# A change to a kernel

A Trainium2 kernel in raw Bass. Each change is traced through the code before it is run; then its result is given, and at the end why.

## The inputs

From the reference program:

~~~python
kernel_name = 'mk_flamingo_gated_d4_seqx_r8_4c2d30'
~~~

The reference program's inputs, by name, type and shape:

~~~text
x: float32 [16, 56, 256]
ctx_512: float32 [16, 1500, 64]
g_xattn: float32 [4]
g_ffn: float32 [4]
L0_xattn_Wq: float32 [256, 256]
L0_xattn_Wkv_expand: float32 [512, 64]
L0_xattn_Wout: float32 [256, 256]
L0_ffn_router_weight: float32 [64, 256]
L0_ffn_router_bias: float32 [64]
L0_ffn_expert_bias: float32 [64, 256]
L1_xattn_Wq: float32 [2048, 256]
L1_xattn_w_kc_q: float32 [16, 128, 192]
L1_xattn_w_kc_kv: float32 [16, 128, 64]
L1_xattn_W_qr: float32 [16, 192, 64]
L1_xattn_W_kr: float32 [16, 64, 64]
L1_xattn_Wo: float32 [256, 2048]
L1_ffn_w_gate: float32 [1024, 256]
L1_ffn_w_up: float32 [1024, 256]
L1_ffn_w_down: float32 [256, 1024]
L2_xattn_Wq: float32 [2048, 256]
L2_xattn_w_kc_q: float32 [16, 128, 192]
L2_xattn_w_kc_kv: float32 [16, 128, 64]
L2_xattn_W_qr: float32 [16, 192, 64]
L2_xattn_W_kr: float32 [16, 64, 64]
L2_xattn_Wo: float32 [256, 2048]
L2_ffn_SU_ug: float32 [256]
L2_ffn_SU_dp: float32 [1024]
L2_ffn_Wscale_ug: float32 [2048]
L2_ffn_Wscale_dp: float32 [256]
L2_ffn_W_up: float32 [1024, 256]
L2_ffn_W_gate: float32 [1024, 256]
L2_ffn_W_down: float32 [256, 1024]
L3_xattn_Wq: float32 [256, 256]
L3_xattn_Wkv_expand: float32 [512, 64]
L3_xattn_Wout: float32 [256, 256]
L3_ffn_router_w: float32 [8, 256]
L3_ffn_w_gate_up: float32 [8, 256, 1024]
L3_ffn_w_down: float32 [8, 512, 256]
L3_ffn_shared_gate_up: float32 [256, 1024]
L3_ffn_shared_down: float32 [512, 256]
~~~

## The kernel

This version passes the check below. Parts that the changes do not touch are left out, as marked.

~~~python
from contextlib import ExitStack
import numpy as np
import concourse.bass as bass
from concourse import mybir
F32 = mybir.dt.float32
F32R = mybir.dt.float32r
BF16 = mybir.dt.bfloat16
ACT = mybir.ActivationFunctionType
ALU = mybir.AluOpType
X = mybir.AxisListType.X
B, S, C = 16, 56, 256
T = B * S
TP = 2 * S
NT = T // TP
HALF = T // 2
CC = C // 128
LK, DC = 1500, 64
NH = 16
HP = NH // 2
HD = C // NH
SK = 64
KT, KP = 12, 125
DQ = 192
# ... lines 24 to 26 left out
SLOT_TILES = (T - NE) // 128 + NE
# ... lines 28 to 31 left out
def constants():
    def tables(length, dim):
# ... lines 34 to 36 left out
    def hadamard(n):
        h = np.ones((1, 1), np.float32)
        while h.shape[0] < n:
            h = np.block([[h, h], [h, -h]])
        return np.ascontiguousarray(h, np.float32)
# ... lines 42 to 47 stand in the diff
    turned = np.where(i < DQ // 2, 1, -1).astype(np.float32) * sin[:, (i + DQ // 2) % DQ]
    c["rope_q"] = np.ascontiguousarray(
        np.stack([cos[:, i], turned])[:, :, :3 * 128].reshape(2, S, 3, 128).transpose(3, 0, 2, 1)).astype(np.float32)
# ... lines 51 to 60 left out
        self.eng, self.sem, self.n = eng, sem, 0
# ... lines 62 to 65 left out
class Alloc:
    def __init__(self, nc, ctx, stage):
        self.nc, self.ctx, self.stage = nc, ctx, stage
    def sb(self, name, shape, dt=F32):
        return self.ctx.enter_context(self.nc.sbuf_tensor(f"{self.stage}_{name}", shape, dt))
    def ps(self, name, shape, dt=F32):
        return self.ctx.enter_context(self.nc.psum_tensor(f"{self.stage}_{name}", shape, dt))
    def sem(self, name):
        s = self.nc.alloc_semaphore(f"{self.stage}_{name}")
        USED.append(s)
        return s
# ... lines 77 to 81 left out
class Norm:
    def __init__(self, nc, a, g, turned=None):
# ... lines 84 to 89 left out
        self.turned = turned or a.ps("ln_turned", [128, 2, 512])
# ... lines 91 to 96 left out
        self.xnT_ready = a.sem("ln_xnT_ready")
    def vector(self, dve):
# ... lines 99 to 105 left out
        dve.reciprocal(self.rstd[:, :], self.std[:, :]).then_inc(self.scale_ready, 1)
# ... lines 107 to 113 left out
    def scalar(self, act):
        g = self.g
        act.wait_ge(self.mv_ready, NT)
        act.activation(self.std[:, :], self.mv[:, :, 1], ACT.Sqrt, bias=g.eps[0:TP, 0:1]).then_inc(self.std_ready, 1)
        for t in range(NT):
            act.wait_ge(self.turned_ready, t + 1)
            act.copy(g.xnT[:, :, t * TP:(t + 1) * TP],
                     self.turned[:, t % 2, 0:2 * TP].rearrange("p (c n) -> p c n", c=CC)).then_inc(self.xnT_ready, 1)
# ... lines 122 to 134 left out
        came = a.sem("came")
# ... lines 136 to 140 left out
            def _(sp):
                sp.dma_start(g.x[:, :, :], d["x"].rearrange("(t p) c -> p t c", p=TP)).then_inc(came, 16)
                sp.dma_start(g.ident[:, :], d["ident"]).then_inc(came, 16)
                sp.dma_start(raw[:, 0:4], d["g_xattn"].partition_broadcast(128)).then_inc(came, 16)
                sp.dma_start(raw[:, 4:8], d["g_ffn"].partition_broadcast(128)).then_inc(came, 16)
            @block.vector
            def _(dve):
                dve.memset(g.eps[:, :], EPS).then_inc(set_, 1)
            @block.scalar
            def _(act):
                act.wait_ge(came, 64)
                act.activation(g.gates[:, :], raw[:, :], ACT.Tanh).then_inc(done, 1)
# ... lines 153 to 158 left out
            def _(sp):
                sp.dma_start(out.rearrange("(t p) c -> p t c", p=TP), g.x[:, :, :]).then_inc(stored, 16)
                sp.wait_ge(stored, 16)
def causal_attention(nc, g, d, layer, magnitudes=None, ahead=None):
    gate = g.gates[0:TP, layer:layer + 1]
    NP = B // 2
    with ExitStack() as ctx:
        a = Alloc(nc, ctx, f"xattn{layer}")
        wq = a.sb("wq", [128, CC, C])
# ... lines 168 to 185 left out
        norm = Norm(nc, a, g)
# ... lines 187 to 189 left out
        ps_y = a.ps("ps_y", [128, 512])
        came = a.sem("came")
        zeroed = a.sem("zeroed")
        prod = a.sem("prod")
        taken = a.sem("taken")
        keys_ready = a.sem("keys_ready")
        scores_done = a.sem("scores_done")
# ... lines 197 to 200 left out
        turned = a.sem("turned")
# ... lines 202 to 208 left out
        with nc.Block() as block:
# ... lines 210 to 348 left out
            def _(dve):
# ... lines 350 to 367 left out
                def normalise(p):
# ... lines 369 to 375 left out
                def add(p):
# ... lines 377 to 387 left out
def top8_ffn(nc, g, d):
    E = 64
    gate = g.gates[0:TP, 4:5]
    with ExitStack() as ctx:
# ... lines 392 to 403 left out
        norm = Norm(nc, a, g)
        ps_l = a.ps("ps_l", [128, 512])
        ps_t = a.ps("ps_t", [128, 2, 512])
        ps_y = a.ps("ps_y", [128, 2, 512])
        came = a.sem("came")
# ... lines 409 to 412 left out
        turned = a.sem("turned")
# ... lines 414 to 417 left out
        with nc.Block() as block:
            @block.sync
            def _(sp):
                sp.dma_start(rw[:, :, :], d["L0_rw"].rearrange("(c p) n -> p c n", p=128)).then_inc(came, 16)
                sp.dma_start(bias[:, :], d["L0_rb"].partition_broadcast(TP)).then_inc(came, 16)
                sp.dma_start(eb[:, :], d["L0_eb"]).then_inc(came, 16)
            @block.tensor
            def _(pe):
                norm.tensor(pe)
                pe.wait_ge(came, 48)
                for t in range(NT):
                    pe.wait_ge(norm.xnT_ready, t + 1)
# ... lines 430 to 434 left out
                for t in range(NT):
                    if t >= 2:
                        pe.wait_ge(wT_ready, t - 1)
                    pe.transpose(ps_t[0:E, t % 2, 0:TP], e[:, t, :], g.ident[0:TP, 0:TP]).then_inc(turned, 1)
# ... lines 439 to 441 left out
                    pe.matmul(ps_y[0:TP, t % 2, 0:C], wT[:, t, :], eb[:, :], start=True, stop=True).then_inc(y_done, 1)
            @block.scalar
            def _(act):
                norm.scalar(act)
                act.wait_ge(shifted, 1)
                act.activation(e[:, :, :], e[:, :, :], ACT.Exp).then_inc(exp_done, 1)
                for t in range(NT):
                    act.wait_ge(turned, t + 1)
                    act.copy(wT[:, t, :], ps_t[0:E, t % 2, 0:TP]).then_inc(wT_ready, 1)
            @block.vector
            def _(dve):
# ... lines 453 to 460 left out
                dve.tensor_tensor(e[:, :, :], e[:, :, :], wide(mx[:, :]), ALU.subtract).then_inc(shifted, 1)
# ... lines 462 to 471 left out
                for t in range(NT):
# ... lines 473 to 477 left out
                    step(dve.scalar_tensor_tensor(out=g.x[:, t, :], in0=y[:, t, :], scalar=gate, in1=g.x[:, t, :],
                                                  op0=ALU.mult, op1=ALU.add))
# ... lines 480 to 487 stand in the diff
            pe.wait_ge(f["taken"], j - 1)
        for e in range(2):
            last = pe.matmul(f["ps"][64 * e:64 * e + 64, j % 2, 0:C], wkv[:, 2 * j + e, :], wo[:, 2 * j + e, :],
                             start=True, stop=True)
        last.then_inc(f["folded"], 1)
def out_weights_scalar(act, f, fold):
    for j in range(HP):
        act.wait_ge(f["folded"], j + 1)
        act.copy(fold[:, j, :], f["ps"][:, j % 2, 0:C]).then_inc(f["taken"], 1)
def queries_plain(nc, g, d, q, fold):
    IC = DQ // 2
    with ExitStack() as ctx:
# ... lines 500 to 560 stand in the diff
                    for h in range(2):
                        if n >= 2:
# ... lines 563 to 565 left out
                                             start=(c == 0), stop=(c == CC - 1))
                        last.then_inc(q_done, 1)
# ... lines 568 to 584 stand in the diff
                    act.copy(q[:, j, h * HALF:(h + 1) * HALF], ps_q[:, n % 2, 0:HALF]).then_inc(q_taken, 1)
            @block.vector
            def _(dve):
                norm.vector(dve)
def queries_roped(nc, g, d, q, fold):
    with ExitStack() as ctx:
# ... lines 591 to 598 stand in the diff
        G = a.sb("G", [128, CC, NH * DQ])
# ... lines 600 to 616 stand in the diff
                sp.dma_start(wkv[:, :, :], d["L2_wkv"].rearrange("k (h n) -> k h n", h=NH)).then_inc(came_o, 16)
# ... lines 618 to 648 stand in the diff
                        pe.wait_ge(u_ready, 2 * n - 2)
                    for c in range(CC):
                        at = (3 * j + t) * 128
# ... lines 652 to 663 left out
                for n in range(6 * HP + 1):
                    if n < 6 * HP:
                        wide(n)
                    if n >= 1:
# ... lines 668 to 694 stand in the diff
                        dve.wait_ge(u_used, n - 1)
                    for v in range(2):
# ... lines 697 to 699 left out
                                          ALU.mult).then_inc(u_ready, 1)
def latent_attention(nc, g, d, layer, q):
# ... lines 702 to 708 stand in the diff
        raw = [a.sb(f"raw{u}", [KP, KT, DC]) for u in range(2)]
# ... lines 710 to 716 stand in the diff
        qB = [a.sb(f"qB{u}", [128, G8], F32R) for u in range(2)]
        w = [a.sb(f"w{u}", [KP, G8]) for u in range(2)]
        mx = a.sb("mx", [128, 2, QTL])
        osb = a.sb("osb", [128, G8])
        rec = a.sb("rec", [64, G8])
        psW = a.ps("psW", [128, 3, 512])
# ... lines 723 to 732 stand in the diff
            body(0, 0)
            body(1, 1)
            with eng.Fori(1, B // 2 - 1) as i:
                body(2 * i, 0)
                body(2 * i + 1, 1)
            body(B - 2, 0)
            body(B - 1, 1)
        with nc.Block() as block:
# ... lines 741 to 761 stand in the diff
                    for lo, hi in ((0, 32), (32, 0)):
                        last = pool.tensor_tensor(turned_half[:, :, lo:lo + 32], raw[u][:, :, hi:hi + 32],
                                                  rope[:, 1, :, lo:lo + 32], ALU.mult)
# ... lines 765 to 781 stand in the diff
                        pe.wait_ge(max_ready, b * QTL + j)
                    for m in range(3):
# ... lines 784 to 786 left out
                def turn_maxima(b, u):
                    pe.wait_ge(max_ready, b * QTL + QTL)
# ... lines 789 to 792 left out
                def scores(b, u, t):
                    if t == 0:
                        pe.wait_ge(row_ready, b + 1)
                        pe.wait_ge(kB_ready, b + 1)
                        pe.wait_ge(qB_ready, b + 1)
                    wait_from(pe, exp_done, b * KT + t)
                    at = slice(t * KP, (t + 1) * KP)
# ... lines 800 to 802 left out
                    last.then_inc(scores_done, 1)
                def attend(b, u, t):
# ... lines 805 to 810 stand in the diff
                                         start=(t == 0), stop=(t == KT - 1))
                    if t == KT - 1:
                        last.then_inc(av_done, 1)
                def batch(b, u):
                    ahead = not (isinstance(b, int) and b == B - 1)
                    for t in range(KT):
                        scores(b, u, t)
                        if t >= 1:
# ... lines 819 to 831 stand in the diff
                each_batch(pe, batch)
# ... lines 833 to 858 stand in the diff
                    act.activation(w[t % 2][:, :].rearrange("p (h n) -> p h n", h=2), psS[0:KP, :, 0:GH],
                                   ACT.Exp).then_inc(exp_done, 1)
                def batch(b, u):
                    ahead = not (isinstance(b, int) and b == B - 1)
                    for t in range(KT):
# ... lines 864 to 898 stand in the diff
                        hi = qA[u][e * 64:e * 64 + 64, :].rearrange("p (j e s) -> p j e s", e=2, s=S)[:, :, e, :]
# ... lines 900 to 951 stand in the diff
        a = Alloc(nc, ctx, f"out{layer}")
        ps = a.ps("ps", [128, 2, 512])
        y_done, x_done = a.sem("y_done"), a.sem("x_done")
        with nc.Block() as block:
            @block.tensor
            def _(pe):
                for t in range(NT):
                    if t >= 2:
                        pe.wait_ge(x_done, t - 1)
                    for j in range(HP):
                        last = pe.matmul(ps[0:TP, t % 2, 0:C], q[:, j, t * TP:(t + 1) * TP], fold[:, j, :],
                                         start=(j == 0), stop=(j == HP - 1))
                    last.then_inc(y_done, 1)
            @block.vector
            def _(dve):
                for t in range(NT):
                    dve.wait_ge(y_done, t + 1)
                    dve.scalar_tensor_tensor(out=g.x[:, t, :], in0=ps[0:TP, t % 2, 0:C], scalar=gate, in1=g.x[:, t, :],
                                             op0=ALU.mult, op1=ALU.add).then_inc(x_done, 1)
# ... lines 971 to 978 left out
def butterflies(eng, step, v, w):
    src, dst = v, w
    for h in (4, 2, 1):
        pick = lambda t, k: t.rearrange("p (a u h) n -> p u a h n", u=2, h=h)[:, k, :, :, :]
# ... lines 983 to 985 left out
        src, dst = dst, src
    return src
def ternary_ffn(nc, g, d):
    gate = g.gates[0:TP, 5:6]
    NF = FF // 128
    with ExitStack() as ctx:
# ... lines 992 to 1016 left out
        ps_y = a.ps("ps_y", [128, 2, 512])
        norm = Norm(nc, a, g, ps_t)
        came, came_w = a.sem("came"), a.sem("came_w")
# ... lines 1020 to 1024 left out
        with nc.Block() as block:
            @block.sync
            def _(sp):
                sp.dma_start(wf[:, 0, :].rearrange("p (c n) -> p c n", c=CC), d["L1_gate"].rearrange("(c p) n -> p c n", p=128)).then_inc(came_w, 16)
                sp.dma_start(wf[:, 1, :].rearrange("p (c n) -> p c n", c=CC), d["L1_up"].rearrange("(c p) n -> p c n", p=128)).then_inc(came_w, 16)
                sp.dma_start(wf[:, 2, :].rearrange("p (c n) -> p c n", c=NF), d["L1_down"].rearrange("(c p) n -> p c n", p=128)).then_inc(came_w, 16)
                sp.dma_start(had256[:, :, :], d["had256"].rearrange("(c p) n -> p c n", p=128)).then_inc(came, 16)
                sp.dma_start(had128[:, :], d["had128"]).then_inc(came, 16)
                sp.dma_start(part[:, :], d["lanes"]).then_inc(came, 16)
            @block.gpsimd
            def _(pool):
                pool.memset(onesm[:, :], 1.0).then_inc(ready, 1)
                pool.tensor_copy(identb[:, :], g.ident[:, :]).then_inc(ready, 1)
# ... lines 1038 to 1131 left out
            def _(dve):
# ... lines 1133 to 1172 left out
                def quantise(t):
                    at = slice(t, t + 1)
# ... lines 1175 to 1184 left out
                def add(t):
# ... lines 1186 to 1216 left out
        ps_g = a.ps("ps_g", [128, 2, 512])
        ps_d = a.ps("ps_d", [128, 2, 512])
        norm = Norm(nc, a, g)
        came = a.sem("came")
# ... lines 1221 to 1225 left out
            def _(sp):
                chunks = lambda v: v.rearrange("(c p) n -> p c n", p=128)
                for dst, src in ((wd[:, :, :], chunks(d["L2_down"])), (had128[:, :], d["had128"]), (had256[:, :, :], chunks(d["had256"])),
                                 (su_ug[:, :], d["L2_su_ug"]), (su_dp[:, :], d["L2_su_dp"]), (sc_ug[:, :], d["L2_sc_ug"]),
                                 (sc_dp[:, :], d["L2_sc_dp"].partition_broadcast(128)),
                                 (wu[:, :, :], chunks(d["L2_up"])), (wg[:, :, :], chunks(d["L2_gate"]))):
                    sp.dma_start(dst, src).then_inc(came, 16)
            @block.gpsimd
            def _(pool):
                pool.wait_ge(came, 144)
                got = butterflies(pool, Chain(pool, pool_chain), wd[:, :, :], wd2[:, :, :])
                pool.memset(s[:, :, :], 0.0).then_inc(wd_ready, 1)
# ... lines 1238 to 1319 left out
def experts_ffn(nc, g, d):
    F4 = F3 // 128
    gate = g.gates[0:TP, 7:8]
    with ExitStack() as ctx:
# ... lines 1324 to 1326 left out
        before = a.sb("before", [TP, TP])
        numbers = a.sb("numbers", [1, SLOT_TILES])
        ones = a.sb("ones", [TP, TP])
# ... lines 1330 to 1332 left out
        first = a.sb("first", [TP, NT])
# ... lines 1334 to 1347 left out
        rows = a.sb("rows", [128, SLOT_TILES, C])
# ... lines 1349 to 1351 left out
        norm = Norm(nc, a, g)
        ps_d = a.ps("ps_d", [128, 2, 512])
        ps_u = a.ps("ps_u", [128, 2, 512])
        ps_g = a.ps("ps_g", [128, 2, 512])
# ... lines 1356 to 1359 left out
            a.sem(n) for n in ("came", "shared_came", "wdn_came", "cleared", "zero_stored", "l_done", "top_ready", "sg_ready",
                               "xs_ready", "own_ready", "places_done", "slots_ready", "scattered", "first_came", "rest_came",
                               "g_done", "u_done", "s_ready", "h_ready", "turned", "xT_ready", "gate_done", "up_done", "silu_done",
                               "inner_ready", "inner_turned", "innerT_ready", "down_done", "y_ready", "y_stored", "o_done", "x_done", "dve_chain"))
# ... lines 1364 to 1368 left out
        with nc.Block() as block:
# ... lines 1370 to 1521 left out
            def _(dve):
# ... lines 1523 to 1585 left out
                for t in range(NT):
                    dve.wait_ge(o_done, t + 1)
                    dve.scalar_tensor_tensor(out=g.x[:, t, :], in0=ps_d[0:TP, t % 2, 0:C], scalar=gate, in1=g.x[:, t, :],
                                             op0=ALU.mult, op1=ALU.add).then_inc(x_done, 1)
                for t in range(NT):
                    dve.wait_ge(gathered[t], 16)
                    dve.wait_ge(x_done, t + 1)
                    dve.scalar_tensor_tensor(out=g.x[:, t, :], in0=g.xn[:, t, :], scalar=gate, in1=g.x[:, t, :],
                                             op0=ALU.mult, op1=ALU.add).then_inc(x_done, 1)
# ... lines 1595 to 1603 left out
        g.ident = a.sb("ident", [128, 128])
# ... lines 1605 to 1623 left out
def layouts(i):
    f = lambda v: np.ascontiguousarray(v)
    r = {"x": f(i["x"].reshape(T, C)), "g_xattn": f(i["g_xattn"].reshape(1, 4)), "g_ffn": f(i["g_ffn"].reshape(1, 4))}
    first = i["ctx_512"][:, :SK].transpose(2, 0, 1)
    r["ctx_first"] = f(np.stack([first, first], 2).reshape(DC, B * 2 * SK))
    for n in (0, 3):
        r[f"L{n}_wq"] = f(i[f"L{n}_xattn_Wq"].T)
        r[f"L{n}_kv"] = f(i[f"L{n}_xattn_Wkv_expand"].T)
        r[f"L{n}_wo"] = f(i[f"L{n}_xattn_Wout"].T)
# ... lines 1633 to 1638 stand in the diff
        r[f"L{n}_wq"] = f(w["Wq"].reshape(NH, HK, C).transpose(1, 0, 2).reshape(HK, NH * C))
        r[f"L{n}_wkrT"] = f(w["W_kr"].transpose(2, 0, 1).reshape(64, NH * DC))
        r[f"L{n}_wkv"] = f(w["w_kc_kv"].transpose(1, 0, 2).reshape(HK, NH * DC))
        r[f"L{n}_wo"] = f(w["Wo"].reshape(C, NH, HK).transpose(2, 1, 0).reshape(HK, NH * C))
        wqrT = w["W_qr"].transpose(2, 0, 1)
# ... lines 1644 to 1646 left out
        else:
            half = DQ // 2
            turned = np.concatenate([wqrT[:, :, half:], wqrT[:, :, :half]], 2)
# ... lines 1650 to 1673 left out
~~~

## The check

Each version is built for the chip and then run in the instruction-level simulator with its race detector on. The run must end, and the outputs must be finite and agree with the reference within bounds. A version can fail by a data race, a semaphore race, a deadlock, NaN or inf, wrong values, a read of memory that it has not written, or a refusal by the build. The simulator fills memory that was never written with NaN and refuses most reads of bytes that still belong to an earlier tile.

## Change 1, to the kernel above

~~~diff
--- before.py
+++ after.py
@@ -42,6 +42,8 @@
     c = {"ident": np.eye(128, dtype=np.float32), "had256": hadamard(256), "had128": hadamard(128)}
     cos, sin = tables(LK, DC)
     signed = np.concatenate([-sin[:, :DC // 2], sin[:, DC // 2:]], 1)
+    c["rope_kT"] = np.ascontiguousarray(
+        np.concatenate([cos.T, signed.T]).reshape(2 * DC, KP, KT).transpose(0, 2, 1).reshape(2 * DC, LK))
     c["rope_k"] = np.stack([cos, signed]).reshape(2, KP, KT * DC)
     cos, sin = tables(S, DQ)
     i = np.arange(QT * 128) % DQ
@@ -480,8 +482,8 @@
 def wait_from(eng, sem, value):
     if not (isinstance(value, int) and value <= 0):
         eng.wait_ge(sem, value)
-def latent_outputs(a):
-    return dict(ps=a.ps("ps_fold", [128, 2, 512]), folded=a.sem("folded"), taken=a.sem("folded_taken"))
+def latent_outputs(a, norm):
+    return dict(ps=norm.turned, folded=a.sem("folded"), taken=a.sem("folded_taken"))
 def out_weights_tensor(pe, f, wkv, wo):
     for j in range(HP):
         if j >= 2:
@@ -500,61 +502,80 @@
         a = Alloc(nc, ctx, "q1")
         wq = a.sb("wq", [128, NH, C])
         wcqT = a.sb("wcqT", [IC, 2, NH, HK])
-        wqrT = a.sb("wqrT", [64, NH, DQ])
-        wkrT = a.sb("wkrT", [64, NH, DC])
+        wqrT = a.sb("wqrT", [128, HP, DQ])
+        wkrT = a.sb("wkrT", [128, HP, 2, DC])
         wkv = a.sb("wkv", [128, NH, DC])
         wo = a.sb("wo", [128, NH, C])
         z = a.sb("z", [IC, 2, 2, 2, DC])
-        y = a.sb("y", [128, 2, 2, DC])
+        y = a.sb("y", [128, 2, 2, 2, DC])
         aw = a.sb("a", [128, HP, CC, 2, DC])
         norm = Norm(nc, a, g)
-        f = latent_outputs(a)
-        ps_z = a.ps("ps_z", [128, 512])
-        ps_y = a.ps("ps_y", [128, 512])
+        f = latent_outputs(a, norm)
+        ps_z = a.ps("ps_z", [128, 2, 512])
+        ps_y = a.ps("ps_y", [128, 2, 512])
         ps_q = a.ps("ps_q", [128, 2, 512])
-        came, came_o = a.sem("came"), a.sem("came_o")
+        zeroed, came_r, came, came_o = a.sem("zeroed"), a.sem("came_r"), a.sem("came"), a.sem("came_o")
         z_done, z_ready, y_done, y_ready, a_done, a_ready, q_done, q_taken = (
             a.sem(n) for n in ("z_done", "z_ready", "y_done", "y_ready", "a_done", "a_ready", "q_done", "q_taken"))
         with nc.Block() as block:
             @block.sync
             def _(sp):
-                sp.dma_start(wqrT[:, :, :], d["L1_wqrT"].rearrange("r (h i) -> r h i", h=NH)).then_inc(came, 16)
-                sp.dma_start(wkrT[:, :, :], d["L1_wkrT"].rearrange("r (h e) -> r h e", h=NH)).then_inc(came, 16)
+                for e in range(2):
+                    sp.dma_start(wqrT[64 * e:64 * e + 64, :, :],
+                                 d["L1_wqrT"].rearrange("r (j e i) -> r j e i", j=HP, e=2)[:, :, e, :]).then_inc(came_r, 16)
+                sp.wait_ge(zeroed, 1)
+                for e in range(2):
+                    sp.dma_start(wkrT[64 * e:64 * e + 64, :, e, :],
+                                 d["L1_wkrT"].rearrange("r (j e n) -> r j e n", j=HP, e=2)[:, :, e, :]).then_inc(came_r, 16)
                 sp.dma_start(wcqT[:, :, :, :], d["L1_wcqT"].rearrange("i (u h k) -> i u h k", u=2, h=NH)).then_inc(came, 16)
                 sp.dma_start(wq[:, :, :], d["L1_wq"].rearrange("k (h n) -> k h n", h=NH)).then_inc(came, 16)
                 sp.dma_start(wkv[:, :, :], d["L1_wkv"].rearrange("k (h n) -> k h n", h=NH)).then_inc(came_o, 16)
                 sp.dma_start(wo[:, :, :], d["L1_wo"].rearrange("k (h n) -> k h n", h=NH)).then_inc(came_o, 16)
+            @block.gpsimd
+            def _(pool):
+                pool.memset(wkrT[:, :, :, :], 0.0).then_inc(zeroed, 1)
             @block.tensor
             def _(pe):
-                pe.wait_ge(came, 64)
-                for j in range(HP):
-                    if j >= 1:
-                        pe.wait_ge(z_ready, j)
+                norm.tensor(pe)
+                def fold_z(j):
+                    if j >= 2:
+                        pe.wait_ge(z_ready, j - 1)
+                    for u in range(2):
+                        last = pe.matmul(ps_z[0:IC, j % 2, u * 128:(u + 1) * 128], wqrT[:, j, u * IC:(u + 1) * IC],
+                                         wkrT[:, j, :, :], start=True, stop=True)
+                    last.then_inc(z_done, 1)
+                def fold_y(j):
+                    pe.wait_ge(z_ready, j + 1)
+                    if j >= 2:
+                        pe.wait_ge(y_ready, j - 1)
                     for e in range(2):
                         for u in range(2):
-                            at = (2 * e + u) * DC
-                            last = pe.matmul(ps_z[0:IC, at:at + DC], wqrT[:, 2 * j + e, u * IC:(u + 1) * IC],
-                                             wkrT[:, 2 * j + e, :], start=True, stop=True)
-                    last.then_inc(z_done, 1)
-                    pe.wait_ge(z_ready, j + 1)
-                    if j >= 1:
-                        pe.wait_ge(a_ready, j)
-                    for e in range(2):
-                        for u in range(2):
-                            last = pe.matmul(ps_y[:, e * DC:(e + 1) * DC], wcqT[:, u, 2 * j + e, :], z[:, j % 2, e, u, :],
+                            last = pe.matmul(ps_y[:, j % 2, e * 128:(e + 1) * 128], wcqT[:, u, 2 * j + e, :], z[:, j % 2, u, :, :],
                                              start=(u == 0), stop=(u == 1))
                     last.then_inc(y_done, 1)
+                def fold_a(j):
                     pe.wait_ge(y_ready, j + 1)
+                    if j >= 2:
+                        pe.wait_ge(a_ready, j - 1)
                     for c in range(CC):
                         for e in range(2):
-                            at = 128 + (2 * c + e) * DC
-                            last = pe.matmul(ps_y[:, at:at + DC], wq[:, 2 * j + e, c * 128:(c + 1) * 128],
-                                             y[:, j % 2, e, :], start=True, stop=True)
+                            at = (2 * c + e) * 128
+                            last = pe.matmul(ps_q[:, j % 2, at:at + 128], wq[:, 2 * j + e, c * 128:(c + 1) * 128],
+                                             y[:, j % 2, e, :, :], start=True, stop=True)
                     last.then_inc(a_done, 1)
+                pe.wait_ge(came_r, 64)
+                for n in range(HP + 2):
+                    if n < HP:
+                        fold_z(n)
+                    if 1 <= n <= HP:
+                        if n == 1:
+                            pe.wait_ge(came, 32)
+                        fold_y(n - 1)
+                    if n >= 2:
+                        fold_a(n - 2)
                 pe.wait_ge(came_o, 32)
+                pe.wait_ge(norm.xnT_ready, NT)
                 out_weights_tensor(pe, f, wkv, wo)
-                norm.tensor(pe)
-                pe.wait_ge(norm.xnT_ready, NT)
                 pe.wait_ge(a_ready, HP)
                 n = 0
                 for j in range(HP):
@@ -568,17 +589,31 @@
                         n += 1
             @block.scalar
             def _(act):
-                for j in range(HP):
+                norm.scalar(act)
+                def take_z(j):
                     act.wait_ge(z_done, j + 1)
                     if j >= 2:
                         act.wait_ge(y_done, j - 1)
-                    act.copy(z[:, j % 2, :, :, :], ps_z[0:IC, 0:4 * DC].rearrange("p (e u n) -> p e u n", e=2, u=2)).then_inc(z_ready, 1)
+                    act.copy(z[:, j % 2, :, :, :].rearrange("p u e n -> p (u e n)"), ps_z[0:IC, j % 2, 0:256]).then_inc(z_ready, 1)
+                def take_y(j):
                     act.wait_ge(y_done, j + 1)
-                    act.copy(y[:, j % 2, :, :], ps_y[:, 0:2 * DC].rearrange("p (e n) -> p e n", e=2)).then_inc(y_ready, 1)
+                    if j >= 2:
+                        act.wait_ge(a_done, j - 1)
+                    act.copy(y[:, j % 2, :, :, :].rearrange("p u e n -> p (u e n)"), ps_y[:, j % 2, 0:256]).then_inc(y_ready, 1)
+                def take_a(j):
                     act.wait_ge(a_done, j + 1)
-                    act.copy(aw[:, j, :, :, :], ps_y[:, 128:128 + 4 * DC].rearrange("p (c e n) -> p c e n", c=2, e=2)).then_inc(a_ready, 1)
+                    src = ps_q[:, j % 2, :].rearrange("p (c e v n) -> p c e v n", c=CC, e=2, v=2)
+                    for e in range(2):
+                        last = act.copy(aw[:, j, :, e, :], src[:, :, e, e, :])
+                    last.then_inc(a_ready, 1)
+                for n in range(HP + 2):
+                    if n < HP:
+                        take_z(n)
+                    if 1 <= n <= HP:
+                        take_y(n - 1)
+                    if n >= 2:
+                        take_a(n - 2)
                 out_weights_scalar(act, f, fold)
-                norm.scalar(act)
                 for n in range(2 * HP):
                     j, h = n // 2, n % 2
                     act.wait_ge(q_done, n + 1)
@@ -591,8 +626,8 @@
         a = Alloc(nc, ctx, "q2")
         wq = a.sb("wq", [128, NH, C])
         wcq = a.sb("wcq", [128, NH, DQ])
-        wqrT = a.sb("wqrT", [64, 2, NH, DQ])
-        wkrT = a.sb("wkrT", [64, NH, DC])
+        wqrT = a.sb("wqrT", [128, 2, HP, 2, DQ])
+        wkrT = a.sb("wkrT", [128, HP, 2, DC])
         wkv = a.sb("wkv", [128, NH, DC])
         wo = a.sb("wo", [128, NH, C])
         rope = a.sb("rope", [128, 2, 3, S])
@@ -600,17 +635,22 @@
         z = a.sb("z", [128, HP, 3, 2, 2, DC])
         ur = a.sb("u_roped", [128, 2, 2, HALF])
         norm = Norm(nc, a, g)
-        f = latent_outputs(a)
+        f = latent_outputs(a, norm)
         ps_g = a.ps("ps_g", [128, 2, 512])
         ps_q = a.ps("ps_q", [128, 2, 512])
-        came, came_o = a.sem("came"), a.sem("came_o")
+        came_r, came, came_o = a.sem("came_r"), a.sem("came"), a.sem("came_o")
         zeroed, z_done, z_ready, g_done, g_ready, u_done, u_ready, q_done, q_taken, u_used = (
             a.sem(n) for n in ("zeroed", "z_done", "z_ready", "g_done", "g_ready", "u_done", "u_ready", "q_done", "q_taken", "u_used"))
         with nc.Block() as block:
             @block.sync
             def _(sp):
-                sp.dma_start(wqrT[:, :, :, :], d["L2_wqrT"].rearrange("r (v h i) -> r v h i", v=2, h=NH)).then_inc(came, 16)
-                sp.dma_start(wkrT[:, :, :], d["L2_wkrT"].rearrange("r (h e) -> r h e", h=NH)).then_inc(came, 16)
+                sp.wait_ge(zeroed, 2)
+                for e in range(2):
+                    for v in range(2):
+                        sp.dma_start(wqrT[64 * e:64 * e + 64, v, :, e, :],
+                                     d["L2_wqrT"].rearrange("r (v j e i) -> r v j e i", v=2, j=HP, e=2)[:, v, :, e, :]).then_inc(came_r, 16)
+                    sp.dma_start(wkrT[64 * e:64 * e + 64, :, e, :],
+                                 d["L2_wkrT"].rearrange("r (j e n) -> r j e n", j=HP, e=2)[:, :, e, :]).then_inc(came_r, 16)
                 sp.dma_start(wcq[:, :, :], d["L2_wcq"].rearrange("k (h i) -> k h i", h=NH)).then_inc(came, 16)
                 sp.dma_start(wq[:, :, :], d["L2_wq"].rearrange("k (h n) -> k h n", h=NH)).then_inc(came, 16)
                 sp.dma_start(rope[:, :, :, :], d["rope_q"]).then_inc(came, 16)
@@ -618,31 +658,34 @@
                 sp.dma_start(wo[:, :, :], d["L2_wo"].rearrange("k (h n) -> k h n", h=NH)).then_inc(came_o, 16)
             @block.gpsimd
             def _(pool):
-                pool.memset(z[:, :, :, :, :, :], 0.0).then_inc(zeroed, 1)
+                pool.memset(wkrT[:, :, :, :], 0.0).then_inc(zeroed, 1)
+                pool.memset(wqrT[:, :, :, :, :], 0.0).then_inc(zeroed, 1)
             @block.tensor
             def _(pe):
-                pe.wait_ge(came, 80)
-                for j in range(HP):
-                    if j >= 2:
-                        pe.wait_ge(z_ready, j - 1)
-                    for v in range(2):
-                        for t, e, i0, i1, row in ((0, 0, 0, 128, 0), (1, 0, 128, 192, 0), (1, 1, 0, 64, 64), (2, 1, 64, 192, 0)):
-                            at = (2 * t + v) * DC
-                            last = pe.matmul(ps_g[row:row + i1 - i0, j % 2, at:at + DC], wqrT[:, v, 2 * j + e, i0:i1],
-                                             wkrT[:, 2 * j + e, :], start=True, stop=True)
+                norm.tensor(pe)
+                pe.wait_ge(came_r, 96)
+                for n in range(2 * HP):
+                    j, v = n // 2, n % 2
+                    if n >= 2:
+                        pe.wait_ge(z_ready, n - 1)
+                    for t in range(3):
+                        last = pe.matmul(ps_q[:, n % 2, t * 128:(t + 1) * 128],
+                                         wqrT[:, v, j, :, :].rearrange("p e i -> p (e i)")[:, t * 128:(t + 1) * 128],
+                                         wkrT[:, j, :, :], start=True, stop=True)
                     last.then_inc(z_done, 1)
-                pe.wait_ge(z_ready, HP)
-                for n in range(2 * NH):
-                    h, c = n // 2, n % 2
-                    if n >= 2:
-                        pe.wait_ge(g_ready, n - 1)
-                    pe.matmul(ps_g[:, n % 2, 0:DQ], wq[:, h, c * 128:(c + 1) * 128], wcq[:, h, :],
-                              start=True, stop=True).then_inc(g_done, 1)
+                pe.wait_ge(came, 48)
+                for h in range(NH):
+                    if h >= 2:
+                        pe.wait_ge(g_ready, h - 1)
+                    for c in range(CC):
+                        last = pe.matmul(ps_g[:, h % 2, c * DQ:(c + 1) * DQ], wq[:, h, c * 128:(c + 1) * 128], wcq[:, h, :],
+                                         start=True, stop=True)
+                    last.then_inc(g_done, 1)
                 pe.wait_ge(came_o, 32)
+                pe.wait_ge(norm.xnT_ready, NT)
                 out_weights_tensor(pe, f, wkv, wo)
-                norm.tensor(pe)
-                pe.wait_ge(norm.xnT_ready, NT)
-                pe.wait_ge(g_ready, 2 * NH)
+                pe.wait_ge(z_ready, 2 * HP)
+                pe.wait_ge(g_ready, NH)
                 def wide(n):
                     j, h, t = n // 6, n // 3 % 2, n % 3
                     if n >= 2:
@@ -668,27 +711,22 @@
                         narrow(n - 1)
             @block.scalar
             def _(act):
-                act.wait_ge(zeroed, 1)
-                for j in range(HP):
-                    act.wait_ge(z_done, j + 1)
-                    src = ps_g[:, j % 2, 0:6 * DC].rearrange("p (t v n) -> p t v n", t=3, v=2)
-                    act.copy(z[:, j, 0, :, 0, :], src[:, 0, :, :])
-                    act.copy(z[:, j, 2, :, 1, :], src[:, 2, :, :])
-                    act.copy(z[0:64, j, 1, :, 0, :], src[0:64, 1, :, :])
-                    act.copy(z[64:128, j, 1, :, 1, :], src[64:128, 1, :, :]).then_inc(z_ready, 1)
-                for n in range(2 * NH):
-                    h, c = n // 2, n % 2
-                    act.wait_ge(g_done, n + 1)
-                    act.copy(G[:, c, h * DQ:(h + 1) * DQ], ps_g[:, n % 2, 0:DQ]).then_inc(g_ready, 1)
+                norm.scalar(act)
+                for n in range(2 * HP):
+                    act.wait_ge(z_done, n + 1)
+                    act.copy(z[:, n // 2, :, n % 2, :, :].rearrange("p t e n -> p t (e n)"),
+                             ps_q[:, n % 2, 0:3 * 128].rearrange("p (t n) -> p t n", t=3)).then_inc(z_ready, 1)
+                for h in range(NH):
+                    act.wait_ge(g_done, h + 1)
+                    act.copy(G[:, :, h * DQ:(h + 1) * DQ], ps_g[:, h % 2, 0:CC * DQ].rearrange("p (c n) -> p c n", c=CC)).then_inc(g_ready, 1)
                 out_weights_scalar(act, f, fold)
-                norm.scalar(act)
                 for n in range(2 * HP):
                     act.wait_ge(u_used, 3 * n + 3)
                     act.copy(q[:, n // 2, (n % 2) * HALF:(n % 2 + 1) * HALF], ps_q[:, n % 2, 0:HALF]).then_inc(q_taken, 1)
             @block.vector
             def _(dve):
                 norm.vector(dve)
-                dve.wait_ge(came, 80)
+                dve.wait_ge(came, 48)
                 for n in range(6 * HP):
                     dve.wait_ge(u_done, n + 1)
                     if n >= 2:
@@ -702,7 +740,7 @@
     G8 = NH * S
     GH = G8 // 2
     QTL = G8 // 128
-    MAX_FROM = 3
+    MAX_FROM = 2
     with ExitStack() as ctx:
         a = Alloc(nc, ctx, f"latent{layer}")
         rope = a.sb("rope", [KP, 2, KT, DC])
@@ -710,7 +748,8 @@
         turned_half = a.sb("turned_half", [KP, KT, DC])
         rows = [a.sb(f"rows{u}", [KP, KT, DC]) for u in range(2)]
         val = [a.sb(f"val{u}", [KP, KT, 128]) for u in range(2)]
-        split = a.sb("split", [KP, KT, 128])
+        ropeT = a.sb("ropeT", [DC, 2, LK])
+        rawT = [a.sb(f"rawT{u}", [DC, 2, LK]) for u in range(2)]
         kA = [a.sb(f"kA{u}", [128, LK], F32R) for u in range(2)]
         kB = [a.sb(f"kB{u}", [128, LK], F32R) for u in range(2)]
         qA = [a.sb(f"qA{u}", [128, G8], F32R) for u in range(2)]
@@ -723,10 +762,11 @@
         psS = a.ps("psS", [128, 2, 512])
         psO = a.ps("psO", [128, 2, 512])
         raw_came = [a.sem(f"raw_came{u}") for u in range(2)]
-        names = ("tables", "ones", "roped", "val_ready", "hi_ready", "split_ready", "k_turned", "kA_ready", "kB_ready", "qA_ready", "qB_ready",
+        rawT_came = [a.sem(f"rawT_came{u}") for u in range(2)]
+        names = ("tables", "tablesT", "filled", "ones", "roped", "val_ready", "productT", "ropedT", "hi_ready", "kA_ready", "kB_ready", "qA_ready", "qB_ready",
                  "max_scores", "max_ready", "row_turned", "row_ready", "scores_done", "exp_done", "av_done",
                  "o_copied", "rec_ready", "o_ready", "pool_chain")
-        (tables, ones, roped, val_ready, hi_ready, split_ready, k_turned, kA_ready, kB_ready, qA_ready, qB_ready,
+        (tables, tablesT, filled, ones, roped, val_ready, productT, ropedT, hi_ready, kA_ready, kB_ready, qA_ready, qB_ready,
          max_scores, max_ready, row_turned, row_ready, scores_done, exp_done, av_done,
          o_copied, rec_ready, o_ready, pool_chain) = (a.sem(n) for n in names)
         def each_batch(eng, body):
@@ -741,21 +781,22 @@
             @block.sync
             def _(sp):
                 ctx_rows = d["ctx"].rearrange("b (p n) -> p b n", p=KP)
+                ctx_cols = d["ctx_cols"].rearrange("b (p n) -> p b n", p=DC)
                 def load(b, u):
                     wait_from(sp, roped, b - 1)
                     sp.dma_start(raw[u][:, :, :].rearrange("p t e -> p (t e)"),
                                  ctx_rows[:, bass.ds(b, 1), :].rearrange("p b n -> p (b n)")).then_inc(raw_came[u], 16)
+                    wait_from(sp, kA_ready, b - 1)
+                    for to, v, at, n in ((0, 0, 0, DC), (0, 1, DC // 2, DC // 2), (DC // 2, 1, 0, DC // 2)):
+                        sp.dma_start(rawT[u][to:to + n, v, :], ctx_cols[at:at + n, bass.ds(b, 1), :].rearrange("p b n -> p (b n)")).then_inc(rawT_came[u], 16)
+                sp.dma_start(ropeT[:, :, :], d["rope_kT"].rearrange("(v p) n -> p v n", v=2)).then_inc(tablesT, 16)
                 sp.dma_start(rope[:, :, :, :], d["rope_k"].rearrange("v p (t e) -> p v t e", t=KT)).then_inc(tables, 16)
                 each_batch(sp, load)
             @block.gpsimd
             def _(pool):
-                for u in range(2):
-                    pool.memset(val[u][:, :, DC:128], 1.0).then_inc(ones, 1)
-                pool.wait_ge(tables, 16)
                 def rope_rows(b, u):
                     pool.wait_ge(raw_came[u], (b // 2 if isinstance(b, int) else (b - u) // 2) * 16 + 16)
                     wait_from(pool, val_ready, b - 1)
-                    wait_from(pool, split_ready, b - 1)
                     wait_from(pool, roped, b)
                     v = rows[u][:, :, :]
                     pool.tensor_tensor(v, raw[u][:, :, :], rope[:, 0, :, :], ALU.mult)
@@ -765,17 +806,27 @@
                     last.then_inc(pool_chain, 1)
                     pool.wait_ge(pool_chain, b + 1)
                     pool.tensor_tensor(v, v, turned_half[:, :, :], ALU.add).then_inc(roped, 1)
-                each_batch(pool, rope_rows)
+                def rope_keys(b, u):
+                    pool.wait_ge(rawT_came[u], (b // 2 if isinstance(b, int) else (b - u) // 2) * 48 + 48)
+                    pool.tensor_tensor(rawT[u][:, :, :], rawT[u][:, :, :], ropeT[:, :, :], ALU.mult).then_inc(productT, 1)
+                    pool.wait_ge(productT, b + 1)
+                    pool.tensor_tensor(rawT[u][:, 0, :], rawT[u][:, 0, :], rawT[u][:, 1, :], ALU.add).then_inc(ropedT, 1)
+                def rope_batch(b, u):
+                    if isinstance(b, int) and b == 0:
+                        pool.wait_ge(tables, 16)
+                        rope_rows(b, u)
+                        for v in range(2):
+                            pool.memset(val[v][:, :, DC:128], 1.0).then_inc(ones, 1)
+                        pool.wait_ge(tablesT, 16)
+                    else:
+                        rope_keys(b, u)
+                        rope_rows(b, u)
+                each_batch(pool, rope_batch)
             @block.tensor
             def _(pe):
-                def turn_context(b, u):
-                    pe.wait_ge(split_ready, b + 1)
-                    wait_from(pe, row_ready, b)
-                    for t in range(KT):
-                        last = pe.transpose(psW[:, t // 4, (t % 4) * KP:(t % 4 + 1) * KP], split[:, t, :], g.ident[0:KP, 0:KP])
-                    last.then_inc(k_turned, 1)
                 def score_for_max(b, u, j):
                     if j == 0:
+                        wait_from(pe, row_ready, b)
                         pe.wait_ge(kA_ready, b + 1)
                         pe.wait_ge(qA_ready, b + 1)
                     else:
@@ -805,6 +856,7 @@
                     pe.wait_ge(exp_done, b * KT + t + 1)
                     if t == 0:
                         pe.wait_ge(val_ready, b + 1)
+                        pe.wait_ge(ones, 2)
                         wait_from(pe, o_copied, 2 * b)
                     for h in range(2):
                         last = pe.matmul(psO[:, h, 0:GH], val[u][:, t, :], w[t % 2][:, h * GH:(h + 1) * GH],
@@ -819,13 +871,10 @@
                             attend(b, u, t - 1)
                         elif not (isinstance(b, int) and b == 0):
                             attend(b - 1, 1 - u, KT - 1)
-                        if ahead and t == 1:
-                            turn_context(b + 1, 1 - u)
                         if ahead and MAX_FROM <= t < MAX_FROM + QTL:
                             score_for_max(b + 1, 1 - u, t - MAX_FROM)
                         if ahead and t == MAX_FROM + QTL:
                             turn_maxima(b + 1, 1 - u)
-                turn_context(0, 0)
                 for j in range(QTL):
                     score_for_max(0, 0, j)
                 turn_maxima(0, 0)
@@ -833,26 +882,19 @@
                 attend(B - 1, 1, KT - 1)
             @block.scalar
             def _(act):
-                def spread_queries(b, u):
-                    wait_from(act, scores_done, (b - 1) * KT)
-                    for e in range(2):
-                        src = q[e * 64:e * 64 + 64, :, bass.ds(b * S, S)]
-                        for r in range(2):
-                            last = act.copy(qA[u][r * 64:r * 64 + 64, :].rearrange("p (j e s) -> p j e s", e=2, s=S)[:, :, e, :], src)
-                    last.then_inc(qA_ready, 1)
-                def take_context(b, u):
-                    act.wait_ge(k_turned, b + 1)
-                    act.copy(kA[u][:, :].rearrange("p (m n) -> p m n", m=3), psW[:, :, 0:500]).then_inc(kA_ready, 1)
+                def copy_keys(b, u):
+                    act.wait_ge(kA_ready, b + 1)
+                    act.copy(kB[u][0:64, :], kA[u][0:64, :].bitcast(F32)).then_inc(kB_ready, 1)
                 def take_maxima(b, u):
                     act.wait_ge(row_turned, b + 1)
-                    act.wait_ge(ones, 6)
+                    act.wait_ge(filled, 4)
                     act.mul(qB[u][64:65, :], psW[:, :, :].rearrange("p a n -> p (a n)")[0:1, 0:G8], -1.0).then_inc(row_ready, 1)
                 def copy_values(b, u):
                     act.wait_ge(roped, b + 1)
                     act.copy(val[u][:, :, 0:DC], rows[u][:, :, :]).then_inc(val_ready, 1)
                 def take_attended(b):
                     act.wait_ge(av_done, b + 1)
-                    wait_from(act, o_ready, 4 * b)
+                    wait_from(act, o_ready, 2 * b)
                     act.copy(osb[:, 0:GH], psO[:, 0, 0:GH]).then_inc(o_copied, 1)
                 def exp(b, u, t):
                     act.wait_ge(scores_done, b * KT + t + 1)
@@ -864,35 +906,38 @@
                         exp(b, u, t)
                         if t == 0 and not (isinstance(b, int) and b == 0):
                             take_attended(b - 1)
-                        if ahead and t == 0:
-                            spread_queries(b + 1, 1 - u)
                         if ahead and t == 2:
-                            take_context(b + 1, 1 - u)
+                            copy_keys(b + 1, 1 - u)
                         if ahead and t == 3:
                             copy_values(b + 1, 1 - u)
                         if ahead and t == MAX_FROM + QTL:
                             take_maxima(b + 1, 1 - u)
                 copy_values(0, 0)
-                spread_queries(0, 0)
-                take_context(0, 0)
+                copy_keys(0, 0)
                 take_maxima(0, 0)
                 each_batch(act, batch)
                 take_attended(B - 1)
             @block.vector
             def _(dve):
                 for u in range(2):
-                    dve.memset(kB[u][64:128, :].bitcast(F32), 0.0).then_inc(ones, 1)
-                    dve.memset(qB[u][64:128, :].bitcast(F32), 0.0).then_inc(ones, 1)
-                dve.wait_ge(ones, 6)
+                    dve.memset(kB[u][64:128, :].bitcast(F32), 0.0).then_inc(filled, 1)
+                    dve.memset(qB[u][64:128, :].bitcast(F32), 0.0).then_inc(filled, 1)
+                dve.wait_ge(filled, 4)
                 for u in range(2):
-                    dve.memset(kB[u][64:65, :].bitcast(F32), 1.0).then_inc(ones, 1)
-                def split_context(b, u):
-                    dve.wait_ge(roped, b + 1)
-                    wait_from(dve, k_turned, b)
-                    v = rows[u][:, :, :]
-                    dve.tensor_copy(split[:, :, 0:DC].bitcast(F32R), v).then_inc(hi_ready, 1)
+                    dve.memset(kB[u][64:65, :].bitcast(F32), 1.0).then_inc(filled, 1)
+                def split_keys(b, u):
+                    dve.wait_ge(ropedT, b + 1)
+                    wait_from(dve, scores_done, (b - 1) * KT)
+                    wait_from(dve, kB_ready, b - 1)
+                    dve.tensor_copy(kA[u][0:64, :], rawT[u][:, 0, :]).then_inc(hi_ready, 1)
                     dve.wait_ge(hi_ready, b + 1)
-                    dve.tensor_tensor(split[:, :, DC:128], v, split[:, :, 0:DC], ALU.subtract).then_inc(split_ready, 1)
+                    dve.tensor_tensor(kA[u][64:128, :], rawT[u][:, 0, :], kA[u][0:64, :].bitcast(F32), ALU.subtract).then_inc(kA_ready, 1)
+                def spread_queries(b, u):
+                    for e in range(2):
+                        src = q[e * 64:e * 64 + 64, :, bass.ds(b * S, S)]
+                        for r in range(2):
+                            last = dve.tensor_copy(qA[u][r * 64:r * 64 + 64, :].rearrange("p (j e s) -> p j e s", e=2, s=S)[:, :, e, :], src)
+                    last.then_inc(qA_ready, 1)
                 def split_queries(b, u):
                     dve.wait_ge(qA_ready, b + 1)
                     for e in range(2):
@@ -900,52 +945,56 @@
                         last = dve.tensor_tensor(qB[u][0:64, :].rearrange("p (j e s) -> p j e s", e=2, s=S)[:, :, e, :],
                                                  q[e * 64:e * 64 + 64, :, bass.ds(b * S, S)], hi.bitcast(F32), ALU.subtract)
                     last.then_inc(qB_ready, 1)
-                def copy_keys(b, u):
-                    dve.wait_ge(kA_ready, b + 1)
-                    dve.tensor_copy(kB[u][0:64, :], kA[u][0:64, :].bitcast(F32)).then_inc(kB_ready, 1)
                 def maximum(b, u, j):
                     dve.wait_ge(max_scores, b * QTL + j + 1)
                     dve.tensor_reduce(mx[:, u, j:j + 1], psW[:, :, 0:500], mybir.AxisListType.XY, ALU.max).then_inc(max_ready, 1)
                 def empty(b):
                     dve.wait_ge(av_done, b + 1)
-                    wait_from(dve, o_ready, 4 * b)
+                    wait_from(dve, o_ready, 2 * b)
                     dve.tensor_copy(osb[:, GH:G8], psO[:, 1, 0:GH]).then_inc(o_copied, 1)
-                def normalise(b, h):
-                    half = slice(h * GH, (h + 1) * GH)
-                    dve.wait_ge(o_copied, 2 * b + 2)
-                    dve.reciprocal(rec[:, half], osb[64:128, half]).then_inc(rec_ready, 1)
-                    dve.wait_ge(rec_ready, 2 * b + h + 1)
+                def invert(b, j):
+                    at = slice(j * 128, (j + 1) * 128)
+                    if j == 0:
+                        dve.wait_ge(o_copied, 2 * b + 2)
+                    dve.reciprocal(rec[:, at], osb[64:128, at]).then_inc(rec_ready, 1)
+                def normalise(b):
+                    dve.wait_ge(rec_ready, (b + 1) * QTL)
                     for e in range(2):
                         pick = lambda v: v.rearrange("p (j e s) -> p j e s", e=2, s=S)[:, :, e, :]
-                        dve.tensor_tensor(q[e * 64:e * 64 + 64, h * HP // 2:(h + 1) * HP // 2, bass.ds(b * S, S)],
-                                          pick(osb[0:64, half]), pick(rec[:, half]), ALU.mult).then_inc(o_ready, 1)
+                        dve.tensor_tensor(q[e * 64:e * 64 + 64, :, bass.ds(b * S, S)], pick(osb[0:64, :]), pick(rec[:, :]),
+                                          ALU.mult).then_inc(o_ready, 1)
                 def batch(b, u):
                     first = isinstance(b, int) and b == 0
                     ahead = not (isinstance(b, int) and b == B - 1)
                     if not first:
                         empty(b - 1)
                     if ahead:
+                        split_keys(b + 1, 1 - u)
+                        spread_queries(b + 1, 1 - u)
+                    for j in range(QTL):
+                        if ahead:
+                            maximum(b + 1, 1 - u, j)
+                        if not first:
+                            invert(b - 1, j)
+                    if ahead:
                         split_queries(b + 1, 1 - u)
                     if not first:
-                        normalise(b - 1, 0)
-                    if ahead:
-                        copy_keys(b + 1, 1 - u)
-                        for j in range(QTL):
-                            maximum(b + 1, 1 - u, j)
-                    if not first:
-                        normalise(b - 1, 1)
-                    if not (isinstance(b, int) and b >= B - 2):
-                        split_context(b + 2, u)
-                split_context(0, 0)
-                split_queries(0, 0)
-                copy_keys(0, 0)
+                        normalise(b - 1)
+                dve.wait_ge(rawT_came[0], 48)
+                dve.wait_ge(tablesT, 16)
+                dve.tensor_tensor(rawT[0][:, :, :], rawT[0][:, :, :], ropeT[:, :, :], ALU.mult).then_inc(productT, 1)
+                dve.wait_ge(productT, 1)
+                dve.tensor_tensor(rawT[0][:, 0, :], rawT[0][:, 0, :], rawT[0][:, 1, :], ALU.add).then_inc(ropedT, 1)
+                split_keys(0, 0)
+                spread_queries(0, 0)
                 for j in range(QTL):
                     maximum(0, 0, j)
-                split_context(1, 1)
+                split_queries(0, 0)
                 each_batch(dve, batch)
                 empty(B - 1)
-                normalise(B - 1, 0)
-                normalise(B - 1, 1)
+                for j in range(QTL):
+                    invert(B - 1, j)
+                normalise(B - 1)
 def latent_output(nc, g, layer, q, fold):
     gate = g.gates[0:TP, layer:layer + 1]
     with ExitStack() as ctx:
@@ -1633,6 +1682,7 @@
     r["L0_rw"] = f(i["L0_ffn_router_weight"].T)
     r["L0_rb"] = f(i["L0_ffn_router_bias"].reshape(1, 64))
     r["L0_eb"] = f(i["L0_ffn_expert_bias"])
+    r["ctx_cols"] = f(i["ctx_512"].reshape(B, KP, KT, DC).transpose(0, 3, 2, 1).reshape(B, DC * LK))
     r["ctx"] = f(i["ctx_512"].reshape(B, LK * DC))
     for n in (1, 2):
         w = {k: i[f"L{n}_xattn_{k}"] for k in ("Wq", "w_kc_q", "w_kc_kv", "W_qr", "W_kr", "Wo")}
~~~

### Trace

1. Hunks in diff order:
   - `constants`: new table `rope_kT`.
   - `latent_outputs`: fold PSUM becomes `norm.turned`.
   - `queries_plain`: head pairs folded as block-diagonal products; `ps_z`, `ps_y` two banks each; new `zeroed`, `came_r`; norm moved first.
   - `queries_roped`: `wqrT`/`wkrT` on 128 partitions, z through `ps_q`, one G copy per head; norm first.
   - `latent_attention`: `split` gone, `ropeT`/`rawT` added; new `rawT_came`, `tablesT`, `filled`, `productT`, `ropedT`; `MAX_FROM` 2; key copy to ScalarE, query spread to VectorE; `invert`/`normalise`.
   - `layouts`: `ctx_cols`.

2. PSUM in `queries_plain`: `norm.turned` 2, `ps_z` 2, `ps_y` 2, `ps_q` 2, so 8 banks of 8. Does the fold overwrite a live transpose? `pe.wait_ge(norm.xnT_ready, NT)` precedes `out_weights_tensor`, so ScalarE has copied all 8 tiles.

3. Plain folds. `came_r` gets four DMAs, 64; `came` two, 32; `came_o` two, 32; each wait is a total. `sp.wait_ge(zeroed, 1)` puts the `wkrT` loads behind the memset. `fold_z` yields columns (e, n) with off-diagonal zeros. `fold_y` yields blocks e by e'; `fold_a` fills 4×128 = 512 columns, and `take_a` picks `src[:, :, e, e, :]`. Values agree.

4. Could the pipeline of step 3 lock up?
   - n=0: PE does z(0).
   - n=2: `fold_z(2)` needs `z_ready` 1, `fold_y(1)` needs 2, `fold_a(0)` needs `y_ready` 1. ScalarE's earlier trips supply these.
   - n=3: `take_z(3)` needs `y_done` 2, issued by PE at n=2.
   - n=9: only `fold_a(7)`, needing `y_ready` 8 and `a_ready` 6.

   No cycle appears. Queries reuse `ps_q` only after `a_ready` HP.

5. Roped queries. `came_r` gets six DMAs, 96; `came` three, 48, and VectorE also waits 48. Both memsets precede the loads by `zeroed` 2. Each z product is 3×128 columns; z is now written whole, so its lost memset leaves no hole. G uses 2×192 = 384 columns of a bank. `z_ready` 16 and `g_ready` 16 close the reuse of `ps_q` and `ps_g`.

6. Latent space and tables. `ropeT` adds 12000 bytes and `rawT` 24000, `split` gives back 6144. The stage totals about 122.5 KB; `q` (28672), `fold` (8192) and the visible globals leave it far below the 208 KiB that the Trainium skill's SBUF page gives. Column order in `rope_kT` and `ctx_cols` is t·125+p, as the old transposes had. The swapped half rows meet `signed` in the same order as `turned_half`.

7. Removed waits. `split_ready` goes with its reader. The psW reuse formerly guarded in `turn_context` is now `wait_from(pe, row_ready, b)` in the first maximum product. `spread_queries` lost its `scores_done` wait, but `split_keys` just ahead on VectorE waits `scores_done (b-1)*KT`. kB overwriting is covered through `kA_ready`, which that same wait precedes. `val` ones are guarded by `pe.wait_ge(ones, 2)`.

8. Output side. `o_ready` now rises 2 per batch, and both uses became `2 * b`. `rec_ready` rises 7 per batch, waited as `(b + 1) * QTL`. Both hold. In-order trips: PE at t=2 needs `split_keys(b+1)`, which needs `av_done` from PE's t=0; no cycle.

9. Now `productT`. VectorE does batch 0: `dve.tensor_tensor(rawT[0]...).then_inc(productT, 1)` then `dve.wait_ge(productT, 1)`. GpSimd does batch 1 onward in `rope_keys`: `.then_inc(productT, 1)` then `pool.wait_ge(productT, b + 1)`. Is GpSimd's first increment ordered after VectorE's?
   - GpSimd before it waits: `tables` 16, `raw_came[0]` 16, its own `pool_chain` 1, `tablesT` 16, `rawT_came[1]` 48.
   - `val_ready` waits at b=0 have value -1 and are dropped by `wait_from`.
   - `rawT_came[1]` comes from `load(1, 1)`, whose waits `roped` 0 and `kA_ready` 0 are dropped too.

   None of these depends on VectorE.

10. Consequence: with VectorE late (its memsets and `rawT_came[0]` come first), GpSimd's batch-1 product may take `productT` from 0 to 1. VectorE's `wait_ge(productT, 1)` would then be met by the wrong increment, and its add would read `rawT[0]` while its product is still in flight. The Trainium skill's VectorE page says its pipeline flush does not make a same-engine read after write safe, so that wait is the needed guard.

11. `ropedT` has the same form. GpSimd's wait on `productT` 2 orders it after VectorE's product, not after VectorE's batch-0 add. GpSimd's batch-1 `then_inc(ropedT, 1)` can therefore make `ropedT` 1 first, meeting `split_keys(0, 0)`'s `dve.wait_ge(ropedT, b + 1)` before the batch-0 add is complete.

12. Do other shared counters show this? `filled` belongs to VectorE alone and `ones` to GpSimd alone. `o_copied` has two producers, but each next pair is gated by `o_ready 2*b`, which follows the wait for the last pair. `rawT_came[0]`'s second load waits `kA_ready` 1, after VectorE's wait for 48. Only `productT` and `ropedT` are open.

13. Weighing. Typical timing favours VectorE: GpSimd first ropes rows of batch 0 and fills `val`, so values would probably come out right. The missing order is structural, however, and an order-based detector should meet it at the start of the first latent stage. The forecast is a semaphore race on `productT`, with `ropedT` beside it; a data race on `rawT[0]` is the secondary form.

Verdict before the run: it fails with a semaphore race (chance of passing: 12 in 100).

### Result

The version failed with a semaphore race.

~~~text
SemaphoreRace: DVE (I-2979) waits for semaphore $177 latent1_productT >= 1, which can be met by DVE (I-2977) (incremented it to 1) and also by Pool (I-1659) (incremented it to 2): on hardware the wait may pass after either.
~~~

## Trying a fix

Step 10 found this: the message's DVE wait for `latent1_productT >= 1` may count Pool's batch-1 increment, 2 in this run. Step 11's `ropedT` shares the slip. A repair must order both Pool increments after VectorE's; one wait on `ropedT` at the head of `rope_keys` does that.

~~~diff
--- before.py
+++ after.py
@@ -808,4 +808,5 @@
                     pool.tensor_tensor(v, v, turned_half[:, :, :], ALU.add).then_inc(roped, 1)
                 def rope_keys(b, u):
+                    pool.wait_ge(ropedT, b)
                     pool.wait_ge(rawT_came[u], (b // 2 if isinstance(b, int) else (b - u) // 2) * 48 + 48)
                     pool.tensor_tensor(rawT[u][:, :, :], rawT[u][:, :, :], ropeT[:, :, :], ALU.mult).then_inc(productT, 1)
~~~

At batch 1 the new wait needs VectorE's batch-0 add, which follows its `productT` wait. Pool's `productT` increment therefore comes after that wait, and its `ropedT` increment after the one that `split_keys(0, 0)` counts. Later trips wait only for Pool's own earlier add. VectorE's prologue needs only loads and `tablesT` before that add, so no cycle appears. No semaphore or space is added. The main risk is a fault that the first one hid, perhaps on left-out lines. Chance of passing: 84 in 100.

The patched version passed the check.

The run confirms that the one wait suffices for the check; the patched version was not run on a chip. The patch cures both counters but gives up an overlap: GpSimd's batch-1 product now waits for VectorE's batch-0 add, although the two use different `rawT` tiles. The forecast's "needs only loads and `tablesT`" is false: VectorE also waits for its own `filled` 4 and `productT` 1. Its "A repair must order both Pool increments after VectorE's" is too strict: increments ordered after VectorE's waits would be safe too, and semaphores of its own for VectorE's batch-0 trip, with the later counts adjusted, would need no such order.

## Why change 1 failed

Where every increment is of 1 and the waiting engine does not otherwise know of all those that the wait counts, as here, a wait for a count is safe from an increment that it did not count only if that increment is ordered after the wait, or after the increments that it counted. Before the change GpSimd alone raised `roped`, so one engine's order protected the rotation.

A chip could be harmed as step 10 describes. GpSimd has batch 0's rows to do first, so this order looks rare (not run).

The trace in hindsight. The forecast was right, for the right cause. Step 9 decided it: it listed every wait ahead of GpSimd's batch-1 product and found none tied to VectorE; the message confirms that pair. In step 3 the off-diagonal zeros are those of `wkrT`, not of the z that `fold_z` yields, which has no such zeros. The recounted sums hold: the latent tiles total 122520 bytes, `came_r` 64 and 96, `rec_ready` 7 per batch. Step 11's second fault, on `ropedT`, is not in the message, which names only `productT`; in the patched version VectorE still increments `ropedT`, but GpSimd's increment is ordered after VectorE's. The total of step 6 against the limit rested partly on globals that are left out.

To carry over. Where two engines increment one semaphore by 1 each time, as when one takes over the first trip of a loop that the other runs, check each wait for a count on it: if the waiting engine does not otherwise know of all the increments that the wait is meant to count, and an increment that the wait is not meant to count is ordered neither after the wait nor after the increments that it is meant to count, the wait has more than one possible cause.
